# A change to a kernel

A Trainium2 kernel in Tile. Each change is traced through the code before it is run; then its result is given, and at the end why.

## The inputs

From the reference program:

~~~python
kernel_name = 'mk_sandwich_d1_jaxref_r4_2e9ffb'
_drawn_inputs = setup_inputs
def setup_inputs(seed: int=0):
    np.random.seed(seed)
    _w = jnp.asarray
    def _L0_attn_setup():
        import math
        import jax, jax.numpy as jnp
        import numpy as np
        N_HEADS = 16
        D_EMBED = 256
        key = jax.random.key(seed)
        ks = jax.random.split(key, 5)
        b, l, d = (2, 512, D_EMBED)
        return {'x': jax.random.normal(ks[0], (b, l, d), dtype=jnp.float32), 'w_in': jax.random.normal(ks[1], (3 * d, d), dtype=jnp.float32) * 0.02, 'b_in': jax.random.normal(ks[2], (3 * d,), dtype=jnp.float32) * 0.02, 'w_out': jax.random.normal(ks[3], (d, d), dtype=jnp.float32) * 0.02, 'b_out': jax.random.normal(ks[4], (d,), dtype=jnp.float32) * 0.02}
    _L0_attn_in = _L0_attn_setup()
    def _L0_ffn_setup():
        import jax, jax.numpy as jnp
        import numpy as np
        B, S, D, F, E, R = (4, 512, 256, 1024, 8, 4)
        key = jax.random.key(seed)
        ks = jax.random.split(key, 8)
        s_in = 1.0 / np.sqrt(D)
        s_ff = 1.0 / np.sqrt(F)
        return {'hidden_states': jax.random.normal(ks[0], (B, S, D), jnp.float32), 'gate_W': jax.random.normal(ks[1], (E, D), jnp.float32) * s_in, 'gate_b': jnp.zeros((E,), jnp.float32), 'wi_W': jax.random.normal(ks[2], (F, D), jnp.float32) * s_in, 'wi_b': jnp.zeros((F,), jnp.float32), 'wo_W': jax.random.normal(ks[3], (D, F), jnp.float32) * s_ff, 'wo_b': jnp.zeros((D,), jnp.float32), 'lora_A': jax.random.normal(ks[4], (E, R, D), jnp.float32) * s_in, 'lora_B': jax.random.normal(ks[5], (E, F, R), jnp.float32) * 0.02}
    _L0_ffn_in = _L0_ffn_setup()
    _d = {'L0_attn_x': _L0_attn_in['x'], 'L0_attn_w_in': _L0_attn_in['w_in'], 'L0_attn_b_in': _L0_attn_in['b_in'], 'L0_attn_w_out': _L0_attn_in['w_out'], 'L0_attn_b_out': _L0_attn_in['b_out'], 'L0_ffn_gate_W': _L0_ffn_in['gate_W'], 'L0_ffn_gate_b': _L0_ffn_in['gate_b'], 'L0_ffn_wi_W': _L0_ffn_in['wi_W'], 'L0_ffn_wi_b': _L0_ffn_in['wi_b'], 'L0_ffn_wo_W': _L0_ffn_in['wo_W'], 'L0_ffn_wo_b': _L0_ffn_in['wo_b'], 'L0_ffn_lora_A': _L0_ffn_in['lora_A'], 'L0_ffn_lora_B': _L0_ffn_in['lora_B']}
    _x0 = _d['L0_attn_x']
    _d['L0_attn_x'] = jax.random.normal(jax.random.fold_in(jax.random.key(seed), 1), (8, 512, 256), dtype=_x0.dtype)
    del _x0
    return _d
def setup_inputs(seed=0):
    import zlib
    import numpy as np
    out = dict(_drawn_inputs(seed))
    spreads = {'L0_ffn_gate_b': (0.0, 0.1), 'L0_ffn_wi_b': (0.0, 0.1), 'L0_ffn_wo_b': (0.0, 0.1)}
    factors = {}
    for name, (base, spread) in spreads.items():
        noise = np.random.default_rng([zlib.crc32(name.encode()), seed]).standard_normal(out[name].shape)
        drawn = base * np.exp(spread * noise) if base else spread * noise
        out[name] = jnp.asarray(drawn.astype(out[name].dtype))
    for name, factor in factors.items():
        out[name] = (out[name] * factor).astype(out[name].dtype)
    return out
~~~

## The kernel

This version passes the check below.

~~~python
from contextlib import ExitStack
import numpy as np
import concourse.bass as bass
import concourse.tile as tile
from concourse import mybir
from concourse._compat import with_exitstack
from concourse.masks import make_identity
F32 = mybir.dt.float32
AF = mybir.ActivationFunctionType
ALU = mybir.AluOpType
AX = mybir.AxisListType
P = 128
H = 16
HD = 16
NE = 8
R = 4
EPS = 1e-5
SCALE = 0.25
@with_exitstack
def kernel_body(
    ctx: ExitStack,
    tc: tile.TileContext,
    x: bass.AP,
    wqk: bass.AP,
    bqk: bass.AP,
    wv: bass.AP,
    bv: bass.AP,
    wout: bass.AP,
    bout: bass.AP,
    wga: bass.AP,
    gb: bass.AP,
    wi: bass.AP,
    wib: bass.AP,
    lb: bass.AP,
    wo: bass.AP,
    wob: bass.AP,
    out: bass.AP,
):
    nc = tc.nc
    B, L, D = x.shape
    NC = L // P
    ND = D // P
    NF = wi.shape[2] // P
    NG = H // 4
    const = ctx.enter_context(tc.tile_pool(name="const", bufs=1))
    io = ctx.enter_context(tc.tile_pool(name="io", bufs=3))
    work = ctx.enter_context(tc.tile_pool(name="work", bufs=2))
    small = ctx.enter_context(tc.tile_pool(name="small", bufs=3))
    ps_s = ctx.enter_context(tc.tile_pool(name="ps_s", bufs=3, space=bass.MemoryType.PSUM))
    ps_w = ctx.enter_context(tc.tile_pool(name="ps_w", bufs=2, space=bass.MemoryType.PSUM))
    xts = {}
    def load_x(b):
        xts[b] = io.tile([P, NC, D], F32, tag="xt", name=f"xt_{b}")
        nc.sync.dma_start(out=xts[b], in_=x[b].rearrange("(p c) d -> p c d", c=NC))
    load_x(0)
    def resident(name, src):
        t = const.tile(list(src.shape), F32, tag=name, name=name)
        nc.sync.dma_start(out=t, in_=src)
        return t
    def on_all_partitions(name, src):
        t = const.tile([P, src.shape[0]], F32, tag=name, name=name)
        nc.sync.dma_start(out=t, in_=src.partition_broadcast(P))
        return t
    wqk_sb = resident("wqk", wqk)
    bqk_sb = resident("bqk", bqk)
    wv_sb = resident("wv", wv)
    bv_sb = on_all_partitions("bv", bv)
    load_x(1)
    wout_sb = resident("wout", wout)
    bout_sb = on_all_partitions("bout", bout)
    wga_sb = resident("wga", wga)
    gb_sb = on_all_partitions("gb", gb)
    wi_sb = resident("wi", wi)
    wib_sb = resident("wib", wib)
    lb_sb = resident("lb", lb)
    wo_sb = resident("wo", wo)
    wob_sb = on_all_partitions("wob", wob)
    ident = const.tile([P, P], F32, tag="ident", name="ident")
    make_identity(nc, ident)
    mhalf = const.tile([P, NC], F32, tag="mhalf", name="mhalf")
    nc.gpsimd.memset(mhalf, -0.5)
    rank = const.tile([P, NE], F32, tag="rank", name="rank")
    for e in range(NE):
        nc.gpsimd.memset(rank[:, e : e + 1], float(NE - e))
    bq_sb = const.tile([P, NG], F32, tag="bq", name="bq")
    nc.vector.tensor_scalar_mul(bq_sb, bqk_sb[:, 0, :], SCALE)
    def over_tokens(v, n):
        return v.unsqueeze(1).to_broadcast([P, NC, n])
    def rstd_of(mv, name):
        rstd = small.tile([P, NC], F32, tag="rstd", name=name)
        nc.gpsimd.tensor_scalar(rstd, mv[:, :, 1], EPS, None, ALU.add)
        nc.gpsimd.tensor_tensor(rstd, rstd, mhalf, ALU.pow)
        return rstd
    def stats_of(src, c, st, mv):
        nc.vector.bn_stats(st[:, c, :], src[:, c, :])
        nc.vector.bn_aggr(mv[:, c, :], st[:, c, :])
    def others_first(n):
        for _ in range(n):
            yield
    def layernorm(src, name):
        st = small.tile([P, NC, nc.vector.BN_STATS_DIM], F32, tag="st", name=f"st_{name}")
        mv = small.tile([P, NC, nc.vector.BN_AGGR_DIM], F32, tag="mv", name=f"mv_{name}")
        for c in range(NC):
            stats_of(src, c, st, mv)
        yield
        rstd = rstd_of(mv, f"rstd_{name}")
        dst = work.tile([P, NC, D], F32, tag="ln", name=f"ln_{name}")
        for c in range(NC):
            nc.gpsimd.tensor_scalar(
                dst[:, c, :], src[:, c, :], mv[:, c, 0:1], rstd[:, c : c + 1],
                ALU.subtract, ALU.mult,
            )
        yield from others_first(4)
        return dst
    def transposed(src, name, tag):
        dst = work.tile([P, ND, L], F32, tag="T", name=f"{tag}_{name}")
        for dc in range(ND):
            ps = ps_w.tile([P, L], F32, tag="ps", name=f"pst_{tag}_{name}_{dc}")
            for c in range(NC):
                nc.tensor.transpose(
                    ps[:, c * P : (c + 1) * P], src[:, c, dc * P : (dc + 1) * P], ident
                )
            nc.vector.tensor_copy(dst[:, dc, :], ps)
            yield
        return dst
    def project(b, st):
        xn = yield from layernorm(xts[b], f"x_{b}")
        xnT = yield from transposed(xn, f"{b}", "xnT")
        qk = work.tile([P, 2, NG, L], F32, tag="qk", name=f"qk_{b}")
        for g in range(NG):
            for t in range(2):
                ps = ps_w.tile([P, L], F32, tag="ps", name=f"psqk_{b}_{g}_{t}")
                for dc in range(ND):
                    nc.tensor.matmul(
                        ps, wqk_sb[:, dc, t, g, :], xnT[:, dc, :],
                        start=(dc == 0), stop=(dc == ND - 1),
                    )
                nc.scalar.activation(
                    qk[:, t, g, :], ps, AF.Identity,
                    bias=(bq_sb[:, g : g + 1], bqk_sb[:, 1, g : g + 1])[t],
                    scale=(SCALE, 1.0)[t],
                )
                yield
        v = work.tile([P, NC, D], F32, tag="v", name=f"v_{b}")
        for c in range(NC):
            ps = ps_w.tile([P, L], F32, tag="ps", name=f"psv_{b}_{c}")
            for dc in range(ND):
                nc.tensor.matmul(
                    ps[:, :D], xnT[:, dc, c * P : (c + 1) * P], wv_sb[:, dc, :],
                    start=(dc == 0), stop=(dc == ND - 1),
                )
            nc.vector.tensor_add(v[:, c, :], ps[:, :D], bv_sb)
            yield
        st["qk"], st["v"] = qk, v
    def scores(b, st):
        qk = st["qk"]
        esum = work.tile([P, NC, H], F32, tag="esum", name=f"esum_{b}")
        for c in range(NC):
            for g in range(NG):
                for j in range(2):
                    sc = ps_s.tile([P, 2, L], F32, tag="sc", name=f"sc_{b}_{c}_{g}_{j}")
                    for i in range(2):
                        r0 = 32 * (2 * j + i)
                        nc.tensor.matmul(
                            sc[:, i, :],
                            qk[r0 : r0 + HD, 0, g, c * P : (c + 1) * P],
                            qk[r0 : r0 + HD, 1, g, :],
                            start=True, stop=True,
                        )
                    nmax = small.tile([P, 2], F32, tag="nmax", name=f"nmax_{b}_{c}_{g}_{j}")
                    nc.vector.tensor_reduce(nmax, sc, AX.X, ALU.max, negate=True)
                    for i in range(2):
                        h = 4 * g + 2 * j + i
                        nc.scalar.activation(
                            sc[:, i, :], sc[:, i, :], AF.Exp, bias=nmax[:, i : i + 1],
                            accum_out=esum[:, c, h : h + 1],
                        )
                    yield
        st["esum"] = esum
    def attend_and_feed(b, st):
        esum, v = st["esum"], st["v"]
        rden = small.tile([P, NC, H], F32, tag="rden", name=f"rden_{b}")
        nc.vector.reciprocal(rden, esum)
        asum = small.tile([P, NC, H], F32, tag="asum", name=f"asum_{b}")
        nc.vector.tensor_mul(asum, esum, rden)
        o = work.tile([P, NC, D], F32, tag="o", name=f"o_{b}")
        nc.gpsimd.tensor_tensor(
            o.rearrange("p c (h d) -> p (c h) d", d=HD),
            v.rearrange("p c (h d) -> p (c h) d", d=HD),
            asum.rearrange("p c h -> p (c h)").unsqueeze(2).to_broadcast([P, NC * H, HD]),
            ALU.mult,
        )
        yield from others_first(3)
        oT = yield from transposed(o, f"{b}", "oT")
        y = work.tile([P, NC, D], F32, tag="y", name=f"y_{b}")
        for c in range(NC):
            ps = ps_w.tile([P, L], F32, tag="ps", name=f"psy_{b}_{c}")
            for dc in range(ND):
                nc.tensor.matmul(
                    ps[:, :D], oT[:, dc, c * P : (c + 1) * P], wout_sb[:, dc, :],
                    start=(dc == 0), stop=(dc == ND - 1),
                )
            nc.vector.tensor_add(y[:, c, :], ps[:, :D], bout_sb)
            yield
        yn = yield from layernorm(y, f"y_{b}")
        x1 = work.tile([P, NC, D], F32, tag="x1", name=f"x1_{b}")
        nc.gpsimd.tensor_tensor(x1, xts.pop(b), yn, ALU.add)
        yield
        x2 = yield from layernorm(x1, f"x1_{b}")
        x2T = yield from transposed(x2, f"{b}", "x2T")
        psg = ps_w.tile([P, NC, NE + NE * R], F32, tag="ps", name=f"psg_{b}")
        for c in range(NC):
            for dc in range(ND):
                nc.tensor.matmul(
                    psg[:, c, :], x2T[:, dc, c * P : (c + 1) * P], wga_sb[:, dc, :],
                    start=(dc == 0), stop=(dc == ND - 1),
                )
        yield
        lg = small.tile([P, NC, NE], F32, tag="lg", name=f"lg_{b}")
        nc.vector.tensor_add(lg, psg[:, :, :NE], over_tokens(gb_sb, NE))
        best = small.tile([P, NC], F32, tag="best", name=f"best_{b}")
        nc.vector.tensor_reduce(best, lg, AX.X, ALU.max)
        nc.vector.tensor_tensor(
            lg, lg, best.unsqueeze(2).to_broadcast([P, NC, NE]), ALU.is_equal
        )
        nc.vector.tensor_mul(lg, lg, over_tokens(rank, NE))
        first = small.tile([P, NC], F32, tag="first", name=f"first_{b}")
        nc.vector.tensor_reduce(first, lg, AX.X, ALU.max)
        mask = small.tile([P, NC, NE], F32, tag="mask", name=f"mask_{b}")
        nc.vector.tensor_tensor(
            mask, lg, first.unsqueeze(2).to_broadcast([P, NC, NE]), ALU.is_equal
        )
        ax = small.tile([P, NC, NE * R], F32, tag="ax", name=f"ax_{b}")
        for c in range(NC):
            nc.vector.tensor_tensor(
                ax[:, c, :].rearrange("p (e r) -> p e r", r=R),
                psg[:, c, NE:].rearrange("p (e r) -> p e r", r=R),
                mask[:, c, :].unsqueeze(2).to_broadcast([P, NE, R]),
                ALU.mult,
            )
        yield from others_first(3)
        psa = ps_w.tile([P, L], F32, tag="ps", name=f"psa_{b}")
        for c in range(NC):
            nc.tensor.transpose(psa[: NE * R, c * P : (c + 1) * P], ax[:, c, :], ident)
        axT = work.tile([NE * R, L], F32, tag="axT", name=f"axT_{b}")
        nc.vector.tensor_copy(axT, psa[: NE * R, :])
        yield
        hT = work.tile([P, NF, L], F32, tag="hT", name=f"hT_{b}", bufs=1)
        for f in range(NF):
            ps = ps_w.tile([P, L], F32, tag="ps", name=f"psh_{b}_{f}")
            for dc in range(ND):
                nc.tensor.matmul(
                    ps, wi_sb[:, dc, f * P : (f + 1) * P], x2T[:, dc, :],
                    start=(dc == 0), stop=False,
                )
            nc.tensor.matmul(ps, lb_sb[:, f * P : (f + 1) * P], axT, start=False, stop=True)
            nc.scalar.activation(hT[:, f, :], ps, AF.Relu, bias=wib_sb[:, f : f + 1])
            yield
        z = work.tile([P, NC, D], F32, tag="z", name=f"z_{b}")
        for c in range(NC):
            ps = ps_w.tile([P, L], F32, tag="ps", name=f"psz_{b}_{c}")
            for f in range(NF):
                nc.tensor.matmul(
                    ps[:, :D], hT[:, f, c * P : (c + 1) * P], wo_sb[:, f, :],
                    start=(f == 0), stop=(f == NF - 1),
                )
            nc.vector.tensor_add(z[:, c, :], ps[:, :D], wob_sb)
            yield
        zn = yield from layernorm(z, f"z_{b}")
        res = io.tile([P, NC, D], F32, tag="res", name=f"res_{b}")
        nc.gpsimd.tensor_tensor(res, x1, zn, ALU.add)
        nc.sync.dma_start(out=out[b].rearrange("(p c) d -> p c d", c=NC), in_=res)
        yield
    state = [{} for _ in range(B)]
    for _ in project(0, state[0]):
        pass
    def beside(b):
        if b + 2 < B:
            load_x(b + 2)
        if b > 0:
            yield from attend_and_feed(b - 1, state[b - 1])
        if b + 1 < B:
            yield from project(b + 1, state[b + 1])
    for b in range(B):
        filler = beside(b)
        for _ in scores(b, state[b]):
            next(filler, None)
            next(filler, None)
        for _ in filler:
            pass
    for _ in attend_and_feed(B - 1, state[B - 1]):
        pass
def _k_major(w):
    n, k = w.shape
    return w.T.reshape(k // P, P, n).transpose(1, 0, 2)
def _laid_out(L0_attn_x, L0_attn_w_in, L0_attn_b_in, L0_attn_w_out, L0_attn_b_out,
              L0_ffn_gate_W, L0_ffn_gate_b, L0_ffn_wi_W, L0_ffn_wi_b, L0_ffn_wo_W, L0_ffn_wo_b,
              L0_ffn_lora_A, L0_ffn_lora_B):
    D = L0_attn_x.shape[-1]
    F = L0_ffn_wi_W.shape[0]
    w_in = L0_attn_w_in.reshape(H, 3, HD, D)
    b_in = L0_attn_b_in.reshape(H, 3, HD)
    wqk = np.zeros((2, H, 32, D), w_in.dtype)
    wqk[:, :, :HD] = w_in[:, :2].transpose(1, 0, 2, 3)
    bqk = np.zeros((2, H, 32), b_in.dtype)
    bqk[:, :, :HD] = b_in[:, :2].transpose(1, 0, 2)
    return {
        "x": L0_attn_x,
        "wqk": _k_major(wqk.reshape(-1, D)).reshape(P, D // P, 2, H // 4, P),
        "bqk": bqk.reshape(2, H // 4, P).transpose(2, 0, 1),
        "wv": _k_major(w_in[:, 2].reshape(-1, D)),
        "bv": b_in[:, 2].reshape(-1),
        "wout": _k_major(L0_attn_w_out),
        "bout": L0_attn_b_out,
        "wga": _k_major(np.concatenate([L0_ffn_gate_W, L0_ffn_lora_A.reshape(-1, D)])),
        "gb": L0_ffn_gate_b,
        "wi": _k_major(L0_ffn_wi_W),
        "wib": L0_ffn_wi_b.reshape(F // P, P).T,
        "lb": L0_ffn_lora_B.transpose(0, 2, 1).reshape(-1, F),
        "wo": _k_major(L0_ffn_wo_W),
        "wob": L0_ffn_wo_b,
    }
def kernel(**inputs):
    import concourse.bacc as bacc
    from concourse.bass_utils import run_bass_kernel_spmd
    nc = bacc.Bacc("TRN2", target_bir_lowering=False, num_devices=1)
    arrays, args = {}, []
    for name, a in _laid_out(**{k: np.asarray(v) for k, v in inputs.items()}).items():
        a = np.ascontiguousarray(a)
        arrays[f"in_{name}"] = a
        args.append(
            nc.dram_tensor(
                f"in_{name}", a.shape, mybir.dt.from_np(a.dtype), kind="ExternalInput"
            ).ap()
        )
    args.append(
        nc.dram_tensor("out", arrays["in_x"].shape, F32, kind="ExternalOutput").ap()
    )
    with tile.TileContext(nc) as tc:
        kernel_body(tc, *args)
    return run_bass_kernel_spmd(nc, [arrays], core_ids=[0]).results[0]["out"]
~~~

## The check

Each version is built for the chip and then run in the instruction-level simulator with its race detector on. The run must end, and the outputs must be finite and agree with the reference within bounds. A version can fail by a data race, a semaphore race, a deadlock, NaN or inf, wrong values, a read of memory that it has not written, or a refusal by the build. The simulator fills memory that was never written with NaN and refuses most reads of bytes that still belong to an earlier tile. Tile gives a tile its slot at its first write; tiles of one tag take their slots in the order in which the code first writes them, while other ready work may be reordered; a deadlock over slots is found when the kernel is built.

## Change 1, to the kernel above

~~~diff
--- before.py
+++ after.py
@@ -6,6 +6,7 @@
 from concourse._compat import with_exitstack
 from concourse.masks import make_identity
 F32 = mybir.dt.float32
+F32R = mybir.dt.float32r
 AF = mybir.ActivationFunctionType
 ALU = mybir.AluOpType
 AX = mybir.AxisListType
@@ -30,8 +31,8 @@
     wga: bass.AP,
     gb: bass.AP,
     wi: bass.AP,
-    wib: bass.AP,
     lb: bass.AP,
+    low: bass.AP,
     wo: bass.AP,
     wob: bass.AP,
     out: bass.AP,
@@ -40,41 +41,65 @@
     B, L, D = x.shape
     NC = L // P
     ND = D // P
-    NF = wi.shape[2] // P
-    NG = H // 4
+    F = wi.shape[2]
+    NF = F // P
+    NG = 2
+    NP = 4
+    GA = NE + NE * R
+    KL = lb.shape[0]
+    ER = NE * R
     const = ctx.enter_context(tc.tile_pool(name="const", bufs=1))
     io = ctx.enter_context(tc.tile_pool(name="io", bufs=3))
     work = ctx.enter_context(tc.tile_pool(name="work", bufs=2))
-    small = ctx.enter_context(tc.tile_pool(name="small", bufs=3))
+    small = ctx.enter_context(tc.tile_pool(name="small", bufs=2))
     ps_s = ctx.enter_context(tc.tile_pool(name="ps_s", bufs=3, space=bass.MemoryType.PSUM))
     ps_w = ctx.enter_context(tc.tile_pool(name="ps_w", bufs=2, space=bass.MemoryType.PSUM))
+    def f32(t):
+        return t.bitcast(F32)
     xts = {}
     def load_x(b):
         xts[b] = io.tile([P, NC, D], F32, tag="xt", name=f"xt_{b}")
         nc.sync.dma_start(out=xts[b], in_=x[b].rearrange("(p c) d -> p c d", c=NC))
-    load_x(0)
-    def resident(name, src):
-        t = const.tile(list(src.shape), F32, tag=name, name=name)
-        nc.sync.dma_start(out=t, in_=src)
-        return t
+    def split(hi, lo, src, eng):
+        if eng is nc.gpsimd:
+            eng.tensor_scalar(hi, src, 1.0, 0.0, ALU.mult, ALU.add)
+        else:
+            eng.tensor_copy(hi, src)
+        eng.tensor_tensor(lo, src, f32(hi), ALU.subtract)
+    def flat(t):
+        n = len(t.shape) - 1
+        if n == 1:
+            return t
+        names = "abcdef"[:n]
+        return t.rearrange(f"p {' '.join(names)} -> p ({' '.join(names)})")
+    def weight(name, src, eng, scale=None):
+        hi = const.tile(list(src.shape), F32R, tag=f"{name}h", name=f"{name}h")
+        lo = const.tile(list(src.shape), F32R, tag=f"{name}l", name=f"{name}l")
+        fs, fh, fl = flat(src), flat(hi), flat(lo)
+        n = fs.shape[1]
+        for i in range(0, n, 1024):
+            m = min(1024, n - i)
+            t = work.tile([P, 1024], F32, tag="tok", name=f"{name}_{i}")
+            nc.sync.dma_start(out=t[:, :m], in_=fs[:, i : i + m])
+            split(fh[:, i : i + m], fl[:, i : i + m], t[:, :m], eng)
+        return hi, lo
     def on_all_partitions(name, src):
         t = const.tile([P, src.shape[0]], F32, tag=name, name=name)
         nc.sync.dma_start(out=t, in_=src.partition_broadcast(P))
         return t
-    wqk_sb = resident("wqk", wqk)
-    bqk_sb = resident("bqk", bqk)
-    wv_sb = resident("wv", wv)
-    bv_sb = on_all_partitions("bv", bv)
-    load_x(1)
-    wout_sb = resident("wout", wout)
-    bout_sb = on_all_partitions("bout", bout)
-    wga_sb = resident("wga", wga)
-    gb_sb = on_all_partitions("gb", gb)
-    wi_sb = resident("wi", wi)
-    wib_sb = resident("wib", wib)
-    lb_sb = resident("lb", lb)
-    wo_sb = resident("wo", wo)
-    wob_sb = on_all_partitions("wob", wob)
+    load_x(0)
+    wqk_h = const.tile([P, ND, 2, NG, P], F32R, tag="wqkh", name="wqkh")
+    wqk_l = const.tile([P, ND, 2, NG, P], F32R, tag="wqkl", name="wqkl")
+    wqk_f = work.tile([P, ND, 2, NG, P], F32, tag="tok", name="wqk_f")
+    for dc in range(ND):
+        nc.sync.dma_start(out=wqk_f[:, dc], in_=wqk[:, dc])
+    bqk_sb = const.tile([P, 2, NG], F32, tag="bqk", name="bqk")
+    nc.sync.dma_start(out=bqk_sb, in_=bqk)
+    for dc in range(ND):
+        q_f, k_f = flat(wqk_f[:, dc, 0]), flat(wqk_f[:, dc, 1])
+        nc.vector.tensor_scalar(q_f, q_f, SCALE, None, ALU.mult)
+        split(flat(wqk_h[:, dc]), flat(wqk_l[:, dc]), flat(wqk_f[:, dc]), nc.vector)
+    nc.vector.tensor_scalar(bqk_sb[:, 0], bqk_sb[:, 0], SCALE, None, ALU.mult)
     ident = const.tile([P, P], F32, tag="ident", name="ident")
     make_identity(nc, ident)
     mhalf = const.tile([P, NC], F32, tag="mhalf", name="mhalf")
@@ -82,214 +107,370 @@
     rank = const.tile([P, NE], F32, tag="rank", name="rank")
     for e in range(NE):
         nc.gpsimd.memset(rank[:, e : e + 1], float(NE - e))
-    bq_sb = const.tile([P, NG], F32, tag="bq", name="bq")
-    nc.vector.tensor_scalar_mul(bq_sb, bqk_sb[:, 0, :], SCALE)
-    def over_tokens(v, n):
-        return v.unsqueeze(1).to_broadcast([P, NC, n])
-    def rstd_of(mv, name):
-        rstd = small.tile([P, NC], F32, tag="rstd", name=name)
-        nc.gpsimd.tensor_scalar(rstd, mv[:, :, 1], EPS, None, ALU.add)
-        nc.gpsimd.tensor_tensor(rstd, rstd, mhalf, ALU.pow)
-        return rstd
-    def stats_of(src, c, st, mv):
-        nc.vector.bn_stats(st[:, c, :], src[:, c, :])
-        nc.vector.bn_aggr(mv[:, c, :], st[:, c, :])
-    def others_first(n):
-        for _ in range(n):
-            yield
-    def layernorm(src, name):
+    wv_h, wv_l = weight("wv", wv, nc.gpsimd)
+    bv_sb = on_all_partitions("bv", bv)
+    load_x(1)
+    late = {}
+    def late_weights():
+        late["wout"] = weight("wout", wout, nc.gpsimd)
+        late["bout"] = on_all_partitions("bout", bout)
+        yield
+        t = work.tile([P, ND, GA], F32, tag="tok", name="wga_f")
+        nc.sync.dma_start(out=t, in_=wga)
+        wga_hl = const.tile([P, ND, 2, GA], F32R, tag="wga", name="wga")
+        nc.vector.tensor_copy(wga_hl[:, :, 0], t)
+        nc.vector.tensor_tensor(wga_hl[:, :, 1], t, f32(wga_hl[:, :, 0]), ALU.subtract)
+        late["wga"] = wga_hl
+        late["gb"] = on_all_partitions("gb", gb)
+        yield
+        t = work.tile([P, F], F32, tag="tok", name="lb_f")
+        nc.sync.dma_start(out=t[:KL], in_=lb)
+        low_sb = const.tile([P, 1], F32, tag="low", name="low")
+        nc.sync.dma_start(out=low_sb[:KL], in_=low)
+        lbs = const.tile([P, F], F32R, tag="lbs", name="lbs")
+        hi = work.tile([P, F], F32R, tag="ln", name="lb_h")
+        nc.vector.tensor_copy(hi[:KL], t[:KL])
+        nc.vector.scalar_tensor_tensor(
+            lbs[:KL], f32(hi[:KL]), low_sb[:KL], t[:KL], ALU.mult, ALU.add
+        )
+        late["lbs"] = lbs
+        yield
+        late["wi"] = weight("wi", wi, nc.gpsimd)
+        yield
+        late["wo"] = weight("wo", wo, nc.gpsimd)
+        late["wob"] = on_all_partitions("wob", wob)
+        yield
+    axs_sb = []
+    for i in range(2):
+        t = const.tile([P, L], F32R, tag=f"axs{i}", name=f"axs{i}")
+        nc.vector.memset(f32(t[3 * ER : 4 * ER]), 1.0)
+        axs_sb.append(t)
+    def split_ps(hi, lo, ps, how, bias=None, relu=False):
+        n = ps.shape[1]
+        func = AF.Relu if relu else AF.Identity
+        kw = {} if bias is None else {"bias": bias}
+        if how == "A":
+            nc.scalar.activation(hi, ps, func, **kw)
+            if relu:
+                nc.vector.scalar_tensor_tensor(lo, ps, 0.0, f32(hi), ALU.max, ALU.subtract)
+            elif bias is None:
+                nc.vector.tensor_tensor(lo, ps, f32(hi), ALU.subtract)
+            else:
+                nc.vector.scalar_tensor_tensor(lo, ps, bias, f32(hi), ALU.add, ALU.subtract)
+        else:
+            full = work.tile([P, L], F32, tag="full", name="full", bufs=3)
+            nc.scalar.activation(full[:, :n], ps, func, **kw)
+            nc.gpsimd.tensor_scalar(hi, full[:, :n], 1.0, 0.0, ALU.mult, ALU.add)
+            nc.gpsimd.tensor_tensor(lo, full[:, :n], f32(hi), ALU.subtract)
+    def layernorm(src, cs, name, tag="ln"):
+        n = len(cs)
         st = small.tile([P, NC, nc.vector.BN_STATS_DIM], F32, tag="st", name=f"st_{name}")
         mv = small.tile([P, NC, nc.vector.BN_AGGR_DIM], F32, tag="mv", name=f"mv_{name}")
-        for c in range(NC):
-            stats_of(src, c, st, mv)
-        yield
-        rstd = rstd_of(mv, f"rstd_{name}")
-        dst = work.tile([P, NC, D], F32, tag="ln", name=f"ln_{name}")
-        for c in range(NC):
+        for i, c in enumerate(cs):
+            nc.vector.bn_stats(st[:, i, :], src[:, c, :])
+            nc.vector.bn_aggr(mv[:, i, :], st[:, i, :])
+        yield
+        nr = small.tile([P, 2, NC], F32, tag="nr", name=f"nr_{name}")
+        nc.gpsimd.tensor_scalar(nr[:, 1, :n], mv[:, :n, 1], 1.0, EPS, ALU.mult, ALU.add)
+        nc.gpsimd.tensor_tensor(nr[:, 1, :n], nr[:, 1, :n], mhalf[:, :n], ALU.pow)
+        nc.gpsimd.tensor_scalar(nr[:, 0, :n], mv[:, :n, 0], -1.0, 0.0, ALU.mult, ALU.add)
+        dst = work.tile([P, NC, D], F32, tag=tag, name=f"ln_{name}")
+        for i, c in enumerate(cs):
             nc.gpsimd.tensor_scalar(
-                dst[:, c, :], src[:, c, :], mv[:, c, 0:1], rstd[:, c : c + 1],
-                ALU.subtract, ALU.mult,
-            )
-        yield from others_first(4)
+                dst[:, c, :], src[:, c, :], nr[:, 0, i : i + 1], nr[:, 1, i : i + 1],
+                ALU.add, ALU.mult,
+            )
+        yield
         return dst
-    def transposed(src, name, tag):
-        dst = work.tile([P, ND, L], F32, tag="T", name=f"{tag}_{name}")
+    def transposed(src, cs, dc, name):
+        ps = ps_w.tile([P, L], F32, tag="ps", name=f"pst_{name}_{dc}")
+        for i, c in enumerate(cs):
+            nc.tensor.transpose(
+                ps[:, i * P : (i + 1) * P], src[:, c, dc * P : (dc + 1) * P], ident
+            )
+        return ps[:, : len(cs) * P]
+    def three(ps, wh, wl, xh, xl, start=True, stop=True):
+        terms = [
+            (w, xx)
+            for k in range(len(wh))
+            for w, xx in ((wh[k], xh[k]), (wh[k], xl[k]), (wl[k], xh[k]))
+        ]
+        for i, (w, xx) in enumerate(terms):
+            nc.tensor.matmul(
+                ps, w, xx, start=start and i == 0, stop=stop and i == len(terms) - 1
+            )
+    state = [{} for _ in range(B)]
+    def project(b):
+        st = state[b]
+        allc = list(range(NC))
+        xn = yield from layernorm(xts[b], allc, f"x_{b}")
+        xh = work.tile([P, ND, L], F32R, tag="xnh", name=f"xnh_{b}", bufs=1)
+        xl = work.tile([P, ND, L], F32R, tag="xnl", name=f"xnl_{b}", bufs=1)
         for dc in range(ND):
-            ps = ps_w.tile([P, L], F32, tag="ps", name=f"pst_{tag}_{name}_{dc}")
-            for c in range(NC):
-                nc.tensor.transpose(
-                    ps[:, c * P : (c + 1) * P], src[:, c, dc * P : (dc + 1) * P], ident
-                )
-            nc.vector.tensor_copy(dst[:, dc, :], ps)
+            ps = transposed(xn, allc, dc, f"xn_{b}")
+            split_ps(xh[:, dc, :], xl[:, dc, :], ps, HOW["xn"])
             yield
-        return dst
-    def project(b, st):
-        xn = yield from layernorm(xts[b], f"x_{b}")
-        xnT = yield from transposed(xn, f"{b}", "xnT")
-        qk = work.tile([P, 2, NG, L], F32, tag="qk", name=f"qk_{b}")
+        xhs = [xh[:, dc, :] for dc in range(ND)]
+        xls = [xl[:, dc, :] for dc in range(ND)]
         for g in range(NG):
             for t in range(2):
                 ps = ps_w.tile([P, L], F32, tag="ps", name=f"psqk_{b}_{g}_{t}")
-                for dc in range(ND):
-                    nc.tensor.matmul(
-                        ps, wqk_sb[:, dc, t, g, :], xnT[:, dc, :],
-                        start=(dc == 0), stop=(dc == ND - 1),
-                    )
-                nc.scalar.activation(
-                    qk[:, t, g, :], ps, AF.Identity,
-                    bias=(bq_sb[:, g : g + 1], bqk_sb[:, 1, g : g + 1])[t],
-                    scale=(SCALE, 1.0)[t],
-                )
+                three(
+                    ps,
+                    [wqk_h[:, dc, t, g, :] for dc in range(ND)],
+                    [wqk_l[:, dc, t, g, :] for dc in range(ND)],
+                    xhs, xls,
+                )
+                hl = work.tile([P, 2, L], F32R, tag="hl", name=f"hl_{b}_{g}_{t}")
+                split_ps(
+                    hl[:, 0, :], hl[:, 1, :], ps, HOW["qk"], bias=bqk_sb[:, t, g : g + 1]
+                )
+                rows = work.tile([P, NP, L], F32R, tag="rows", name=f"rows_{b}_{g}_{t}", bufs=4)
+                for i in range(2 * NP):
+                    head = f32(hl[HD * i : HD * (i + 1)])
+                    for u in range(2):
+                        src = (head[:, u : u + 1, :].to_broadcast([HD, 2, L]), head)[t]
+                        r0 = 64 * (i % 2) + 32 * u
+                        nc.sync.dma_start(
+                            out=f32(rows[r0 : r0 + 32, i // 2, :]), in_=src
+                        )
+                st["qk"[t], g] = rows
                 yield
         v = work.tile([P, NC, D], F32, tag="v", name=f"v_{b}")
-        for c in range(NC):
-            ps = ps_w.tile([P, L], F32, tag="ps", name=f"psv_{b}_{c}")
-            for dc in range(ND):
-                nc.tensor.matmul(
-                    ps[:, :D], xnT[:, dc, c * P : (c + 1) * P], wv_sb[:, dc, :],
-                    start=(dc == 0), stop=(dc == ND - 1),
-                )
-            nc.vector.tensor_add(v[:, c, :], ps[:, :D], bv_sb)
-            yield
-        st["qk"], st["v"] = qk, v
-    def scores(b, st):
-        qk = st["qk"]
-        esum = work.tile([P, NC, H], F32, tag="esum", name=f"esum_{b}")
-        for c in range(NC):
-            for g in range(NG):
-                for j in range(2):
-                    sc = ps_s.tile([P, 2, L], F32, tag="sc", name=f"sc_{b}_{c}_{g}_{j}")
-                    for i in range(2):
-                        r0 = 32 * (2 * j + i)
-                        nc.tensor.matmul(
-                            sc[:, i, :],
-                            qk[r0 : r0 + HD, 0, g, c * P : (c + 1) * P],
-                            qk[r0 : r0 + HD, 1, g, :],
-                            start=True, stop=True,
-                        )
-                    nmax = small.tile([P, 2], F32, tag="nmax", name=f"nmax_{b}_{c}_{g}_{j}")
-                    nc.vector.tensor_reduce(nmax, sc, AX.X, ALU.max, negate=True)
-                    for i in range(2):
-                        h = 4 * g + 2 * j + i
-                        nc.scalar.activation(
-                            sc[:, i, :], sc[:, i, :], AF.Exp, bias=nmax[:, i : i + 1],
-                            accum_out=esum[:, c, h : h + 1],
-                        )
-                    yield
-        st["esum"] = esum
-    def attend_and_feed(b, st):
-        esum, v = st["esum"], st["v"]
-        rden = small.tile([P, NC, H], F32, tag="rden", name=f"rden_{b}")
-        nc.vector.reciprocal(rden, esum)
-        asum = small.tile([P, NC, H], F32, tag="asum", name=f"asum_{b}")
-        nc.vector.tensor_mul(asum, esum, rden)
-        o = work.tile([P, NC, D], F32, tag="o", name=f"o_{b}")
+        for c2 in range(NC // 2):
+            ps = ps_w.tile([P, 2, D], F32, tag="ps", name=f"psv_{b}_{c2}")
+            for i in range(2):
+                cols = slice((2 * c2 + i) * P, (2 * c2 + i + 1) * P)
+                three(
+                    ps[:, i, :],
+                    [a[:, cols] for a in xhs], [a[:, cols] for a in xls],
+                    [wv_h[:, dc, :] for dc in range(ND)], [wv_l[:, dc, :] for dc in range(ND)],
+                )
+                yield
+            nc.vector.tensor_tensor(
+                v[:, 2 * c2 : 2 * c2 + 2, :], ps,
+                bv_sb.unsqueeze(1).to_broadcast([P, 2, D]), ALU.add,
+            )
+        st["v"] = v
+    def scores(b, order):
+        st = state[b]
+        if "esum" not in st:
+            st["esum"] = work.tile([P, NC, H], F32, tag="esum", name=f"esum_{b}")
+        esum = st["esum"]
+        for g, c in order:
+            q, k = st["q", g], st["k", g]
+            for j in range(NP):
+                sc = ps_s.tile([P, 2, L], F32, tag="sc", name=f"sc_{b}_{g}_{c}_{j}")
+                for e in range(2):
+                    r0 = 64 * e
+                    nc.tensor.matmul(
+                        sc[:, e, :],
+                        q[r0 : r0 + 64, j, c * P : (c + 1) * P],
+                        k[r0 : r0 + 64, j, :],
+                        start=True, stop=True,
+                    )
+                nmax = small.tile([P, 2], F32, tag="nmax", name=f"nmax_{b}_{g}_{c}_{j}", bufs=6)
+                nc.vector.tensor_reduce(nmax, sc, AX.X, ALU.max, negate=True)
+                for e in range(2):
+                    h = 8 * g + 2 * j + e
+                    nc.scalar.activation(
+                        sc[:, e, :], sc[:, e, :], AF.Exp, bias=nmax[:, e : e + 1],
+                        accum_out=esum[:, c, h : h + 1],
+                    )
+                yield
+    def attend_and_feed(b, cs):
+        st = state[b]
+        n = len(cs)
+        c0, c1 = cs[0], cs[-1] + 1
+        name = f"{b}_{c0}"
+        esum, v = st["esum"][:, c0:c1, :], st["v"][:, c0:c1, :]
+        asum = small.tile([P, NC, H], F32, tag="asum", name=f"asum_{name}")[:, :n, :]
+        nc.vector.reciprocal(asum, esum)
+        nc.vector.tensor_mul(asum, esum, asum)
+        o = work.tile([P, NC, D], F32, tag="tok", name=f"o_{name}")[:, :n, :]
         nc.gpsimd.tensor_tensor(
             o.rearrange("p c (h d) -> p (c h) d", d=HD),
             v.rearrange("p c (h d) -> p (c h) d", d=HD),
-            asum.rearrange("p c h -> p (c h)").unsqueeze(2).to_broadcast([P, NC * H, HD]),
+            asum.rearrange("p c h -> p (c h)").unsqueeze(2).to_broadcast([P, n * H, HD]),
             ALU.mult,
         )
-        yield from others_first(3)
-        oT = yield from transposed(o, f"{b}", "oT")
-        y = work.tile([P, NC, D], F32, tag="y", name=f"y_{b}")
-        for c in range(NC):
-            ps = ps_w.tile([P, L], F32, tag="ps", name=f"psy_{b}_{c}")
+        yield
+        oh = work.tile([P, ND, L], F32R, tag="oh", name=f"oh_{name}", bufs=1)
+        ol = work.tile([P, ND, L], F32R, tag="ol", name=f"ol_{name}", bufs=1)
+        rel = list(range(n))
+        for dc in range(ND):
+            ps = transposed(o, rel, dc, f"o_{name}")
+            split_ps(oh[:, dc, : n * P], ol[:, dc, : n * P], ps, HOW["o"])
+            yield
+        wout_h, wout_l = late["wout"]
+        y = work.tile([P, NC, D], F32, tag="tok", name=f"y_{name}")
+        for c2 in range(n // 2):
+            ps = ps_w.tile([P, 2, D], F32, tag="ps", name=f"psy_{name}_{c2}")
+            for i in range(2):
+                cols = slice((2 * c2 + i) * P, (2 * c2 + i + 1) * P)
+                three(
+                    ps[:, i, :],
+                    [oh[:, dc, cols] for dc in range(ND)],
+                    [ol[:, dc, cols] for dc in range(ND)],
+                    [wout_h[:, dc, :] for dc in range(ND)],
+                    [wout_l[:, dc, :] for dc in range(ND)],
+                )
+                yield
+            nc.vector.tensor_tensor(
+                y[:, 2 * c2 : 2 * c2 + 2, :], ps,
+                late["bout"].unsqueeze(1).to_broadcast([P, 2, D]), ALU.add,
+            )
+        yn = yield from layernorm(y, rel, f"y_{name}")
+        x1 = work.tile([P, NC, D], F32, tag="x1", name=f"x1_{name}")
+        nc.gpsimd.tensor_tensor(x1[:, :n], xts[b][:, c0:c1], yn[:, :n], ALU.add)
+        yield
+        x2 = yield from layernorm(x1, rel, f"x1_{name}")
+        xh = work.tile([P, ND, L], F32R, tag="x2h", name=f"x2h_{name}", bufs=1)
+        xl = work.tile([P, ND, L], F32R, tag="x2l", name=f"x2l_{name}", bufs=1)
+        for dc in range(ND):
+            ps = transposed(x2, rel, dc, f"x2_{name}")
+            split_ps(xh[:, dc, : n * P], xl[:, dc, : n * P], ps, HOW["x2"])
+            yield
+        wga_hl = late["wga"]
+        psg = ps_w.tile([P, NC, 2, GA], F32, tag="ps", name=f"psg_{name}")
+        for c in range(n):
+            cols = slice(c * P, (c + 1) * P)
             for dc in range(ND):
                 nc.tensor.matmul(
-                    ps[:, :D], oT[:, dc, c * P : (c + 1) * P], wout_sb[:, dc, :],
-                    start=(dc == 0), stop=(dc == ND - 1),
-                )
-            nc.vector.tensor_add(y[:, c, :], ps[:, :D], bout_sb)
-            yield
-        yn = yield from layernorm(y, f"y_{b}")
-        x1 = work.tile([P, NC, D], F32, tag="x1", name=f"x1_{b}")
-        nc.gpsimd.tensor_tensor(x1, xts.pop(b), yn, ALU.add)
-        yield
-        x2 = yield from layernorm(x1, f"x1_{b}")
-        x2T = yield from transposed(x2, f"{b}", "x2T")
-        psg = ps_w.tile([P, NC, NE + NE * R], F32, tag="ps", name=f"psg_{b}")
-        for c in range(NC):
-            for dc in range(ND):
+                    psg[:, c], xh[:, dc, cols], wga_hl[:, dc], start=(dc == 0), stop=False
+                )
                 nc.tensor.matmul(
-                    psg[:, c, :], x2T[:, dc, c * P : (c + 1) * P], wga_sb[:, dc, :],
-                    start=(dc == 0), stop=(dc == ND - 1),
-                )
-        yield
-        lg = small.tile([P, NC, NE], F32, tag="lg", name=f"lg_{b}")
-        nc.vector.tensor_add(lg, psg[:, :, :NE], over_tokens(gb_sb, NE))
-        best = small.tile([P, NC], F32, tag="best", name=f"best_{b}")
+                    psg[:, c, 0], xl[:, dc, cols], wga_hl[:, dc, 0],
+                    start=False, stop=(dc == ND - 1),
+                )
+        yield
+        ga = small.tile([P, NC, GA], F32, tag="ga", name=f"ga_{name}")[:, :n]
+        nc.vector.tensor_reduce(ga, psg[:, :n].rearrange("p c t m -> p c m t"), AX.X, ALU.add)
+        lg = small.tile([P, NC, NE], F32, tag="lg", name=f"lg_{name}")[:, :n]
+        nc.vector.tensor_add(
+            lg, ga[:, :, :NE], late["gb"].unsqueeze(1).to_broadcast([P, n, NE])
+        )
+        best = small.tile([P, NC], F32, tag="best", name=f"best_{name}")[:, :n]
         nc.vector.tensor_reduce(best, lg, AX.X, ALU.max)
         nc.vector.tensor_tensor(
-            lg, lg, best.unsqueeze(2).to_broadcast([P, NC, NE]), ALU.is_equal
-        )
-        nc.vector.tensor_mul(lg, lg, over_tokens(rank, NE))
-        first = small.tile([P, NC], F32, tag="first", name=f"first_{b}")
+            lg, lg, best.unsqueeze(2).to_broadcast([P, n, NE]), ALU.is_equal
+        )
+        nc.vector.tensor_mul(lg, lg, rank.unsqueeze(1).to_broadcast([P, n, NE]))
+        first = small.tile([P, NC], F32, tag="first", name=f"first_{name}")[:, :n]
         nc.vector.tensor_reduce(first, lg, AX.X, ALU.max)
-        mask = small.tile([P, NC, NE], F32, tag="mask", name=f"mask_{b}")
         nc.vector.tensor_tensor(
-            mask, lg, first.unsqueeze(2).to_broadcast([P, NC, NE]), ALU.is_equal
-        )
-        ax = small.tile([P, NC, NE * R], F32, tag="ax", name=f"ax_{b}")
-        for c in range(NC):
+            lg, lg, first.unsqueeze(2).to_broadcast([P, n, NE]), ALU.is_equal
+        )
+        ax = small.tile([P, NC, ER], F32, tag="ax", name=f"ax_{name}")[:, :n]
+        nc.vector.tensor_tensor(
+            ax.rearrange("p c (e r) -> p c e r", r=R),
+            ga[:, :, NE:].rearrange("p c (e r) -> p c e r", r=R),
+            lg.unsqueeze(3).to_broadcast([P, n, NE, R]),
+            ALU.mult,
+        )
+        ax3 = small.tile([P, NC, 3, ER], F32R, tag="ax3", name=f"ax3_{name}", bufs=2)[:, :n]
+        nc.vector.tensor_copy(ax3[:, :, 0], ax)
+        nc.vector.tensor_copy(ax3[:, :, 1], ax)
+        nc.vector.tensor_tensor(ax3[:, :, 2], ax, f32(ax3[:, :, 0]), ALU.subtract)
+        yield
+        psa = ps_w.tile([P, L], F32, tag="ps", name=f"psa_{name}")
+        for c in range(n):
+            nc.tensor.transpose(
+                psa[: 3 * ER, c * P : (c + 1) * P],
+                f32(ax3[:, c]).rearrange("p t m -> p (t m)"), ident,
+            )
+        axs = axs_sb[b % 2]
+        nc.scalar.activation(axs[: 3 * ER, : n * P], psa[: 3 * ER, : n * P], AF.Copy)
+        yield
+        (wi_h, wi_l), (wo_h, wo_l), lbs = late["wi"], late["wo"], late["lbs"]
+        z = work.tile([P, NC, D], F32, tag="tok", name=f"z_{name}")
+        for half in range(n // 2):
+            toks = slice(half * 2 * P, (half + 1) * 2 * P)
+            hh, hl = [], []
+            for f2 in range(NF // 2):
+                ps = ps_w.tile([P, 2, 2 * P], F32, tag="ps", name=f"psh_{name}_{half}_{f2}")
+                for i in range(2):
+                    fs = slice((2 * f2 + i) * P, (2 * f2 + i + 1) * P)
+                    three(
+                        ps[:, i, :],
+                        [wi_h[:, dc, fs] for dc in range(ND)],
+                        [wi_l[:, dc, fs] for dc in range(ND)],
+                        [xh[:, dc, toks] for dc in range(ND)],
+                        [xl[:, dc, toks] for dc in range(ND)],
+                        stop=False,
+                    )
+                    nc.tensor.matmul(
+                        ps[:, i, :], lbs[:KL, fs], axs[:KL, toks], start=False, stop=True
+                    )
+                    yield
+                a = work.tile([P, 2, 2 * P], F32R, tag="hTh", name=f"hTh_{name}_{half}_{f2}", bufs=5)
+                c = work.tile([P, 2, 2 * P], F32R, tag="hTl", name=f"hTl_{name}_{half}_{f2}", bufs=5)
+                split_ps(
+                    a.rearrange("p i t -> p (i t)"), c.rearrange("p i t -> p (i t)"),
+                    ps.rearrange("p i t -> p (i t)"), HOW["h"], relu=True,
+                )
+                for i in range(2):
+                    hh.append(a[:, i])
+                    hl.append(c[:, i])
+            yield
+            ps = ps_w.tile([P, 2, D], F32, tag="ps", name=f"psz_{name}_{half}")
+            for i in range(2):
+                cols = slice(i * P, (i + 1) * P)
+                for f0 in range(0, NF, 2):
+                    three(
+                        ps[:, i, :],
+                        [hh[f][:, cols] for f in range(f0, f0 + 2)],
+                        [hl[f][:, cols] for f in range(f0, f0 + 2)],
+                        [wo_h[:, f, :] for f in range(f0, f0 + 2)],
+                        [wo_l[:, f, :] for f in range(f0, f0 + 2)],
+                        start=(f0 == 0), stop=(f0 == NF - 2),
+                    )
+                    yield
             nc.vector.tensor_tensor(
-                ax[:, c, :].rearrange("p (e r) -> p e r", r=R),
-                psg[:, c, NE:].rearrange("p (e r) -> p e r", r=R),
-                mask[:, c, :].unsqueeze(2).to_broadcast([P, NE, R]),
-                ALU.mult,
-            )
-        yield from others_first(3)
-        psa = ps_w.tile([P, L], F32, tag="ps", name=f"psa_{b}")
-        for c in range(NC):
-            nc.tensor.transpose(psa[: NE * R, c * P : (c + 1) * P], ax[:, c, :], ident)
-        axT = work.tile([NE * R, L], F32, tag="axT", name=f"axT_{b}")
-        nc.vector.tensor_copy(axT, psa[: NE * R, :])
-        yield
-        hT = work.tile([P, NF, L], F32, tag="hT", name=f"hT_{b}", bufs=1)
-        for f in range(NF):
-            ps = ps_w.tile([P, L], F32, tag="ps", name=f"psh_{b}_{f}")
-            for dc in range(ND):
-                nc.tensor.matmul(
-                    ps, wi_sb[:, dc, f * P : (f + 1) * P], x2T[:, dc, :],
-                    start=(dc == 0), stop=False,
-                )
-            nc.tensor.matmul(ps, lb_sb[:, f * P : (f + 1) * P], axT, start=False, stop=True)
-            nc.scalar.activation(hT[:, f, :], ps, AF.Relu, bias=wib_sb[:, f : f + 1])
-            yield
-        z = work.tile([P, NC, D], F32, tag="z", name=f"z_{b}")
-        for c in range(NC):
-            ps = ps_w.tile([P, L], F32, tag="ps", name=f"psz_{b}_{c}")
-            for f in range(NF):
-                nc.tensor.matmul(
-                    ps[:, :D], hT[:, f, c * P : (c + 1) * P], wo_sb[:, f, :],
-                    start=(f == 0), stop=(f == NF - 1),
-                )
-            nc.vector.tensor_add(z[:, c, :], ps[:, :D], wob_sb)
-            yield
-        zn = yield from layernorm(z, f"z_{b}")
-        res = io.tile([P, NC, D], F32, tag="res", name=f"res_{b}")
-        nc.gpsimd.tensor_tensor(res, x1, zn, ALU.add)
-        nc.sync.dma_start(out=out[b].rearrange("(p c) d -> p c d", c=NC), in_=res)
-        yield
-    state = [{} for _ in range(B)]
-    for _ in project(0, state[0]):
+                z[:, 2 * half : 2 * half + 2, :], ps,
+                late["wob"].unsqueeze(1).to_broadcast([P, 2, D]), ALU.add,
+            )
+        zn = yield from layernorm(z, rel, f"z_{name}")
+        res = work.tile([P, NC, D], F32, tag="res", name=f"res_{name}", bufs=1)
+        nc.gpsimd.tensor_tensor(res[:, :n], x1[:, :n], zn[:, :n], ALU.add)
+        nc.sync.dma_start(
+            out=out[b].rearrange("(p c) d -> p c d", c=NC)[:, c0:c1], in_=res[:, :n]
+        )
+        yield
+    for _ in project(0):
         pass
     def beside(b):
         if b + 2 < B:
             load_x(b + 2)
+        if b == 0:
+            yield from late_weights()
+        if b + 1 < B:
+            yield from project(b + 1)
         if b > 0:
-            yield from attend_and_feed(b - 1, state[b - 1])
-        if b + 1 < B:
-            yield from project(b + 1, state[b + 1])
+            yield from attend_and_feed(b - 1, list(range(NC)))
+    def run(steps, filler, ratio):
+        owed = 0.0
+        for _ in steps:
+            owed += ratio
+            while owed >= 1:
+                owed -= 1
+                next(filler, None)
     for b in range(B):
         filler = beside(b)
-        for _ in scores(b, state[b]):
-            next(filler, None)
-            next(filler, None)
+        if b < B - 1:
+            run(scores(b, [(g, c) for g in range(NG) for c in range(NC)]), filler, RATIO)
+        else:
+            run(scores(b, [(g, c) for g in range(NG) for c in range(2)]), filler, 2 * RATIO)
+            for _ in filler:
+                pass
+            filler = attend_and_feed(b, [0, 1])
+            run(scores(b, [(g, c) for g in range(NG) for c in range(2, 4)]), filler, RATIO)
         for _ in filler:
             pass
-    for _ in attend_and_feed(B - 1, state[B - 1]):
+    for _ in attend_and_feed(B - 1, [2, 3]):
         pass
+HOW = {"xn": "A", "qk": "B", "o": "B", "x2": "A", "h": "B"}
+RATIO = 2.0
 def _k_major(w):
     n, k = w.shape
     return w.T.reshape(k // P, P, n).transpose(1, 0, 2)
@@ -300,14 +481,16 @@
     F = L0_ffn_wi_W.shape[0]
     w_in = L0_attn_w_in.reshape(H, 3, HD, D)
     b_in = L0_attn_b_in.reshape(H, 3, HD)
-    wqk = np.zeros((2, H, 32, D), w_in.dtype)
-    wqk[:, :, :HD] = w_in[:, :2].transpose(1, 0, 2, 3)
-    bqk = np.zeros((2, H, 32), b_in.dtype)
-    bqk[:, :, :HD] = b_in[:, :2].transpose(1, 0, 2)
+    wqk = w_in[:, :2].swapaxes(0, 1)
+    bqk = b_in[:, :2].swapaxes(0, 1).reshape(2, 2, P)
+    lb = L0_ffn_lora_B.transpose(0, 2, 1).reshape(-1, F)
+    low = np.zeros((3 * NE * R + 2, 1), np.float32)
+    low[NE * R : 2 * NE * R] = -1
+    low[-1] = -1
     return {
         "x": L0_attn_x,
-        "wqk": _k_major(wqk.reshape(-1, D)).reshape(P, D // P, 2, H // 4, P),
-        "bqk": bqk.reshape(2, H // 4, P).transpose(2, 0, 1),
+        "wqk": _k_major(wqk.reshape(-1, D)).reshape(P, D // P, 2, 2, P),
+        "bqk": bqk.transpose(2, 0, 1),
         "wv": _k_major(w_in[:, 2].reshape(-1, D)),
         "bv": b_in[:, 2].reshape(-1),
         "wout": _k_major(L0_attn_w_out),
@@ -315,8 +498,8 @@
         "wga": _k_major(np.concatenate([L0_ffn_gate_W, L0_ffn_lora_A.reshape(-1, D)])),
         "gb": L0_ffn_gate_b,
         "wi": _k_major(L0_ffn_wi_W),
-        "wib": L0_ffn_wi_b.reshape(F // P, P).T,
-        "lb": L0_ffn_lora_B.transpose(0, 2, 1).reshape(-1, F),
+        "lb": np.concatenate([lb, lb, lb, L0_ffn_wi_b[None], L0_ffn_wi_b[None]]),
+        "low": low,
         "wo": _k_major(L0_ffn_wo_W),
         "wob": L0_ffn_wo_b,
     }
~~~

### Trace

1. Hunks in order.
 - `F32R`; `wib` dropped, `low` added; constants NG=2, NP=4, GA=40, KL=98, ER=32; `small` to 2 slots.
 - `split`, `flat`, `weight`: hi/lo const tiles, scratch tag `tok`. `wqk` is loaded and scaled by hand. `load_x(1)` moves.
 - `late_weights`: wout, wga, lbs, wi, wo. Two `axs` const tiles. `split_ps` with tag `full`. `layernorm` takes chunks and uses tag `nr`.
 - `project`: tags `xnh`, `xnl`, `hl`, `rows` (4 slots), with 16 SBUF-to-SBUF DMAs per `rows` tile.
 - `scores`: K=64, order (g, c). `attend_and_feed` takes chunks; tags `oh`, `ol`, `x2h`, `x2l`, `ax3`, `hTh`, `hTl`, `res`.
 - `beside` puts `project(b + 1)` ahead of `attend_and_feed(b - 1)`; the last batch is split in two.
 - Host layouts of wqk, bqk, lb, low.

2. Argument order. `_laid_out` yields ..., wi, lb, low, wo, wob. The signature reads `wi, lb, low, wo, wob, out`. These match.

3. Weight rows. `w_in[:, :2].swapaxes(0,1)` is [2,16,16,256], flattened to 512 rows and then to [P,2,2,2,P]. Column p of (t,g) is head 8g+p//16, dim p%16. `bqk` follows the same order. SCALE is applied to `q_f` before the split and to `bqk_sb[:, 0]` before use, so q is scaled once.

4. Do the duplicated rows give a full product? For q, block u has source `head[:, u:u+1, :].to_broadcast([HD, 2, L])`, so destination row r0+2p+v holds q_u[p]. For k, row r0+2p+v holds k_v[p]. Summing 64 rows gives (qh+ql)(kh+kl). Head i sits in plane i//2 at base 64*(i%2). i=0 fills 0..63 of plane 0, i=5 fills 64..127 of plane 2, and i=7 fills 64..127 of plane 3. `scores` reads plane j at 64e, giving h=8g+2j+e. All 128 partitions are written before the read.

5. Is that DMA legal? The source is [16,2,512] and the destination [32,512], 16384 elements each. Later dims on both sides stay inside one partition's row, which the Trainium skill (DMA: Bandwidth & Descriptors) requires. Both sides are f32 views, so no cast is asked of the sync queue. Whether the builder wants equal shapes is not decided by the printed lines; a small risk stays.

6. PSUM. `sc` takes 2 banks × 3 slots and `ps` 1 × 2, so 8 banks. The row tiles at 0 and 64 write `sc[:, 0]` and `sc[:, 1]`, which are different banks. `psg` is 4·2·40·4 = 1280 B. Does the `start` at c=1 spoil c=0? By the Trainium skill (PSUM — Partial Sum Buffer), it clears bits but not data, and c=0 has no matmul left. Within c, dc=0 writes both planes with start, then xl·wh adds to plane 0, and dc=1 adds to both. Plane 1 never sees `stop=True`; that page says `last_mm` has no observable effect on hardware, so there the values stand. The pairs in psv, psy, psh and psz run i=0 to its end before i=1.

7. LoRA and bias. `lbs = hi*low + t`. Rows 0..31 are rounded lb, 32..63 lb−hi, 64..95 rounded lb, 96 the rounded bias, and 97 its remainder. `ax3` planes are hi, hi, lo, giving hi·hi, hi·lo, lo·hi. Who writes axs rows 96 and 97? `memset(f32(t[3 * ER : 4 * ER]), 1.0)` covers 96..127, and the Copy writes only `axs[: 3 * ER]`. The read `axs[:KL]` is covered. The transpose output has 96 partitions.

8. Splits. Case A with relu: lo = max(ps,0)−hi. Case B reads `full` from SBUF on GpSimd, and no GpSimd instruction touches PSUM. `layernorm` computes (x + (−mean))·rstd. `ax` and the `psg` reduction use three free dims, all on Vector. The new f32r operands of matmul are written as f32r, except `rows` (bytes copied from f32r `hl`) and the exact 1.0 rows. Dropped lo·lo terms are tiny, so the gate's argmax keeps nearly fp32 accuracy.

9. SBUF in bytes per partition.
 - const: wqk 8192, wv 4096, wout 4096, wi 16384, wo 16384, lbs 4096, axs 4096, three biases 3072, ident 512, wga 640, small ones about 200: about 61770.
 - io: 3·4096 = 12288.
 - work: tok 8192, ln 8192, full 6144, xnh+xnl 8192, hl 8192, rows 32768, v 8192, esum 512, oh+ol 8192, x1 8192, x2h+x2l 8192, hTh+hTl 20480, res 4096: 129536.
 - small: (96+32+32+256+640+128+32+32+512+1536)·2 + 6·32 = 6784.
 The total is about 210380 against about 208 KiB. It fits with about 2.4 KB, which is thin.

10. Slots: `rows`. Tiles g0q, g0k, g1q, g1k of b+1 need those of b. The order (g, c) frees g0 after 16 of 32 score steps. Scores of b need only `rows` of b, `sc`, `nmax` and `esum`, none of which waits on `project(b+1)`. While g0 of b+1 waits, two `hl` and two `full` tiles are held; that stalls filler only.

11. Slots: `v`. v(b+1) needs v(b−1), whose last reader is the `o` multiply traced later. Does that multiply need a `ps` slot queued behind psv(b+1)? It reads esum and v and writes `asum` and `o` (tag `tok`), with z(b−2) drained before. It needs no PSUM, so it runs, v(b−1) frees, and psv drains.

12. Slots: `xt`. Load b+2 waits for x1 of b−1, which follows psqk(b+1) in `ps` order. A queue fixed in traced order would hold the `rows` DMAs behind this load. The load is not ready while its slot is held, and ready work may be reordered past it, so the `rows` DMAs can go first.

13. Slots: `hTh`. Four tiles per half against 5 slots; half 1's second tile waits for half 0's psz, which stands earlier in `ps` order.

14. Last batch. c=0,1 for both g are scored before `attend_and_feed(7,[0,1])`; esum columns 2,3 are written before `attend_and_feed(7,[2,3])`. With n=2 every read stops at `n * P` or `:n`, and `psg[:, :n]` likewise. `late` is filled during b=0, whose filler is drained before the first attend at b=1. Scratch `t[:KL]` and `hi[:KL]` are read only where written.

15. Weighing. No step reached a failure. The riskiest access is v(b+1)'s slot together with the `xt` load, closed by the PSUM-free `o` multiply and by reordering of ready work. Remaining doubts are the thin SBUF margin, the unequal DMA shapes and f32r operand rules the builder may hold. The forecast is a pass.

Verdict before the run: it passes the check (chance of passing: 75 in 100).

### Result

The version passed the check.

## Why change 1 passed

A near version read memory that it had not written, or went out of bounds:

~~~text
RuntimeError: Attempt to read data for sbuf tensor esum_7_6391 (id: 825) accessed memory that's potentially conflicting with
  - esum_6_4991 (line 257, id: 648)
~~~

From that version to this one:

~~~diff
--- before.py
+++ after.py
@@ -255,5 +255,7 @@
     def scores(b, order):
         st = state[b]
-        esum = st["esum"] = work.tile([P, NC, H], F32, tag="esum", name=f"esum_{b}")
+        if "esum" not in st:
+            st["esum"] = work.tile([P, NC, H], F32, tag="esum", name=f"esum_{b}")
+        esum = st["esum"]
         for g, c in order:
             q, k = st["q", g], st["k", g]
~~~

The last batch calls `scores` twice, and both calls must leave their sums in one tile. `attend_and_feed(b, [0, 1])` is only a generator when it is created. Its body first runs from `next(filler, None)` after a score step of the second `run`, so its lookup of `st["esum"]` comes after that second call has begun. The guard `if "esum" not in st` keeps the tile that holds columns 0 and 1 from the first call; the second call adds columns 2 and 3.

The near version made a new `esum_7` at each call. By then `st["esum"]` named the second one, in which only chunks 2 and 3 are ever scored, while the filler reads `[:, 0:2, :]`. The tag `esum` has 2 slots: the first `esum_7` follows `esum_5`, the second follows `esum_6`. Columns 0 and 1 of the second therefore still hold bytes of batch 6, and the message names exactly that pair, `esum_7_6391` and `esum_6_4991`. The deciding rule is the check's refusal of a read of bytes that still belong to an earlier tile; the message shows it applied. The other batches call `scores` once, so the guard changes nothing there.

On a chip. No chip run of this version is shown, and a pass in the simulator leaves that open.

The trace in hindsight. Step 14 comes nearest: it pairs the chunks scored with the chunks read in the last batch. It treats `esum` as one tile without quoting `if "esum" not in st` or noting that the filler body starts after the second call, so the real risk is closed only in part. Step 15 names the `v` slot and the `xt` load as riskiest, while the near run broke at `esum`. The run settles the doubts about space, the unequal DMA shapes and the f32r operands for this build and the simulator. Step 12 rests on the stated reordering of ready work; the build found no deadlock. BN_STATS_DIM in step 9's total is not printed.

To carry over. When a change splits a batch into two calls of a function that also makes its result tile, check that both calls share that tile, and check at which `next` a lazy consumer looks it up.
